# A change to a kernel

A Trainium2 kernel in raw Bass. Each change is traced through the code before it is run; then its result is given, and at the end why.

## The inputs

From the reference program:

~~~python
kernel_name = 'mk_adaln_d1_jaxref_r4_dd7f69'
_drawn_inputs = setup_inputs
def setup_inputs(seed: int=0):
    np.random.seed(seed)
    _w = jnp.asarray
    def _L0_attn_setup():
        import jax, jax.numpy as jnp
        import numpy as np
        BH = 32
        BW = 32
        key = jax.random.key(seed)
        k1, k2, k3, k4 = jax.random.split(key, 4)
        B, S, K, N = (2, 512, 1024, 1024)
        data = jax.random.normal(k1, (B, S, K), dtype=jnp.float32)
        weight = jax.random.normal(k2, (N, K), dtype=jnp.float32) * 0.02
        bias = jax.random.normal(k3, (N,), dtype=jnp.float32) * 0.02
        Nb, Kb = (N // BH, K // BW)
        block_on = jax.random.uniform(k4, (Nb, Kb)) < 0.3
        mask = jnp.repeat(jnp.repeat(block_on, BH, axis=0), BW, axis=1).astype(jnp.int32)
        return {'data': data, 'mask': mask, 'weight': weight, 'bias': bias}
    _L0_attn_in = _L0_attn_setup()
    def _L0_ffn_setup():
        import jax, jax.numpy as jnp
        import numpy as np
        D_MODEL = 1024
        D_FF = 2752
        def _dequant_matmul(x, w_int, s):
            w = w_int.astype(jnp.float32) * s
            return x @ w.T
        key = jax.random.key(seed)
        ks = jax.random.split(key, 7)
        x = jax.random.normal(ks[0], (4, 512, D_MODEL), dtype=jnp.float32)
        gate_w = jax.random.randint(ks[1], (D_FF, D_MODEL), -128, 128, dtype=jnp.int32)
        up_w = jax.random.randint(ks[2], (D_FF, D_MODEL), -128, 128, dtype=jnp.int32)
        down_w = jax.random.randint(ks[3], (D_MODEL, D_FF), -128, 128, dtype=jnp.int32)
        gate_s = jax.random.uniform(ks[4], (D_FF, 1), dtype=jnp.float32) * 0.01
        up_s = jax.random.uniform(ks[5], (D_FF, 1), dtype=jnp.float32) * 0.01
        down_s = jax.random.uniform(ks[6], (D_MODEL, 1), dtype=jnp.float32) * 0.01
        return {'x': x, 'gate_w': gate_w, 'gate_s': gate_s, 'up_w': up_w, 'up_s': up_s, 'down_w': down_w, 'down_s': down_s}
    _L0_ffn_in = _L0_ffn_setup()
    _L0_c = _w((lambda *s: np.random.randn(*s).astype(np.float32) * 0.05)(1, 1024))
    _L0_wmod = _w((lambda *s: np.random.randn(*s).astype(np.float32) * 0.05)(1024, 6 * 1024) * 1024 ** (-0.5))
    _d = {'L0_attn_data': _L0_attn_in['data'], 'L0_attn_mask': _L0_attn_in['mask'], 'L0_attn_weight': _L0_attn_in['weight'], 'L0_attn_bias': _L0_attn_in['bias'], 'L0_ffn_gate_w': _L0_ffn_in['gate_w'], 'L0_ffn_gate_s': _L0_ffn_in['gate_s'], 'L0_ffn_up_w': _L0_ffn_in['up_w'], 'L0_ffn_up_s': _L0_ffn_in['up_s'], 'L0_ffn_down_w': _L0_ffn_in['down_w'], 'L0_ffn_down_s': _L0_ffn_in['down_s'], 'L0_c': _L0_c, 'L0_wmod': _L0_wmod}
    _x0 = _d['L0_attn_data']
    _d['L0_attn_data'] = jax.random.normal(jax.random.fold_in(jax.random.key(seed), 1), (1, 2048, 1024), dtype=_x0.dtype)
    del _x0
    return _d
def setup_inputs(seed=0):
    import zlib
    import numpy as np
    out = dict(_drawn_inputs(seed))
    spreads = {}
    factors = {'L0_attn_bias': 7.937}
    for name, (base, spread) in spreads.items():
        noise = np.random.default_rng([zlib.crc32(name.encode()), seed]).standard_normal(out[name].shape)
        drawn = base * np.exp(spread * noise) if base else spread * noise
        out[name] = jnp.asarray(drawn.astype(out[name].dtype))
    for name, factor in factors.items():
        out[name] = (out[name] * factor).astype(out[name].dtype)
    return out
~~~

## The kernel

This version passes the check below. Parts that the changes do not touch are left out, as marked.

~~~python
from contextlib import ExitStack
import concourse.bass as bass
from concourse import mybir
F32 = mybir.dt.float32
F16 = mybir.dt.float16
I32 = mybir.dt.int32
ALU = mybir.AluOpType
ACT = mybir.ActivationFunctionType
AXX = mybir.AxisListType.X
P = 128
EPS = 1e-5
GATE_FLOOR = 0.25
def adaln_kernel(nc, data, mask, weight, bias, gate_w, gate_s, up_w, up_s, down_w, down_s, c_in, wmod, out):
    T, D = data.shape[1], data.shape[2]
    F = gate_w.shape[0]
    Q = 32
    A = P // Q
    KT = D // P
    KA = D // A
    NT = T // P
    H = 512
    FT = F // P
    FL = F - FT * P
    FA = FT * Q
    NF = FT + 1
    assert FL == P // 2 and NF % 2 == 0 and D == 2 * H and KA == KT * Q
    BT = H // P
    NB = T // H
    NQ = 4
    QB = D // Q // NQ
    FC = 3
    CF = FT // FC
    LO = 2048.0
    W_MAX = 128.0
    x_v = data.rearrange("o (n p) d -> (o n) p d", p=P)
    out_v = out.rearrange("o (n p) d -> (o n) p d", p=P)
    x1_d = nc.dram_tensor("x1_scratch", (NT, P, D), F32).ap()
    h_d = nc.dram_tensor("h_scratch", (NT, P, 2 * D), F16).ap()
    h_blk = h_d.rearrange("(b t) p e -> b p t e", t=BT)
    w_v = weight.rearrange("(q b j) (a k) -> q a j b k", q=NQ, j=Q, a=A)
    m_v = mask.rearrange("(q b j) (a k) -> q a j b k", q=NQ, j=Q, a=A)
# ... lines 42 to 46 left out
    with ExitStack() as ctx:
        ctx.enter_context(nc.allow_non_contiguous_dma(reason="the scales of the weights, once, 22 KB"))
        def sem(name):
            return ctx.enter_context(nc.semaphore(name))
        wgu = ctx.enter_context(nc.sbuf_tensor("wgu", [P, FT * 2 * D + D], F16))
        wgu_u = wgu[:, :].rearrange("p (u e) -> p u e", e=D)
        gbs = ctx.enter_context(nc.sbuf_tensor("gbs", [P, D], F32))
        small = ctx.enter_context(nc.sbuf_tensor("small", [P, 304], F32))
        WORK = nc.sbuf_bytes_remaining // 64 * 64
        work = ctx.enter_context(nc.sbuf_tensor("work", [P, WORK // 4], F32))
        top = [0, 0]
        def carve(phase, nbytes, dt=F32):
            o = top[phase]
            top[phase] = o + nbytes
            assert top[phase] <= WORK, (phase, top[phase], WORK)
            v = work[:, o // 4:(o + nbytes) // 4]
            return v if dt == F32 else v.bitcast(dt)
# ... lines 64 to 74 left out
        NS = 3
# ... lines 76 to 85 left out
        DC = A * CF * Q
# ... lines 87 to 89 left out
        wst = [pre[:, 2048 * k:2048 * (k + 1)] for k in range(2)]
        mst = [pre[:, 4096 + 2048 * k:4096 + 2048 * (k + 1)].bitcast(I32) for k in range(2)]
        NM = 3
        PIECE = KT * H
        mp = [pre[:, 8192 + PIECE * k:8192 + PIECE * (k + 1)] for k in range(NM)]
# ... lines 95 to 102 left out
        def cols(n):
            used[0] += n
            assert used[0] <= 304
            return small[:, used[0] - n:used[0]]
        cvec = cols(KT)
        csil = cols(KT)
        colm = cols(4 * KT)
        sgs = cols(NF)
        sus = cols(NF)
        msum = [cols(QB * KT) for _ in range(2)]
        bnst = [cols(12) for _ in range(2)]
        mv = [cols(2) for _ in range(2)]
        ve = [cols(1) for _ in range(2)]
        rstd = [cols(1) for _ in range(2)]
        mhalf = cols(1)
        eps = cols(1)
        one = cols(1)
        two = cols(1)
        bmx = cols(4)
        bma = cols(4)
        sc = cols(10)
        spare = cols(5)
        pA = ctx.enter_context(nc.psum_tensor("pA", [P, 4, H], F32))
        pB = ctx.enter_context(nc.psum_tensor("pB", [P, 4, H], F32))
        z1T, z2T = pB[:, 0:2, :], pB[:, 2:4, :]
        colp = pB[:, 2, 0:2 * KT]
        colp2 = pA[:, 3, 0:2 * KT]
        sump = pB[:, 3, 0:QB * KT]
        rowp = [pB[:, 2:4, :].rearrange("p h n -> p (h n)"),
                pB[:, 0:2, :].rearrange("p h n -> p (h n)")]
        consts_set = sem("consts_set")
        c_loaded = sem("c_loaded")
        silu_c_done = sem("silu_c_done")
        scales_loaded = sem("scales_loaded")
        bias_loaded = sem("bias_loaded")
        ds_loaded = sem("ds_loaded")
        piece_loaded = [sem(f"piece_loaded{k}") for k in range(NM)]
        dve_summed = sem("dve_summed")
        pool_summed = sem("pool_summed")
        piece_scaled = sem("piece_scaled")
        acc_used = sem("acc_used")
        cols2_copied = sem("cols2_copied")
        wm_loaded = [sem(f"wm_loaded{k}") for k in range(2)]
        mask_summed = sem("mask_summed")
        mask_total = sem("mask_total")
        mask_bits = sem("mask_bits")
        w_masked = sem("w_masked")
        w_turned = sem("w_turned")
        cols1_ready = sem("cols1_ready")
        cols2_ready = sem("cols2_ready")
        ga_ready = sem("ga_ready")
        gb_ready = sem("gb_ready")
        bounds_in = sem("bounds_in")
        bounds_out = sem("bounds_out")
        dve_step = sem("dve_step")
# ... lines 158 to 168 left out
        pair_free = sem("pair_free")
# ... lines 170 to 182 left out
        gu_done = sem("gu_done")
        silu_done = sem("silu_done")
        h2_done = sem("h2_done")
        h2hi_done = sem("h2hi_done")
        down_done = sem("down_done")
        down_read = sem("down_read")
        tmp_ready = sem("tmp_ready")
        scaled = sem("scaled")
        res_ready = sem("res_ready")
        x1_loaded = [sem(f"x1_loaded{k}") for k in range(4)]
        res_stored = [sem(f"res_stored{k}") for k in range(4)]
        PIECE_COUNT = [16 * (m // NM + 1) for m in range(12)]
        DVE_SUMMED = {0: 2, 1: 4, 2: 6, 3: 8, 4: 9, 5: 10, 6: 12, 8: 14, 10: 15}
        POOL_SUMMED = {7: 2, 9: 4, 11: 5}
        UNIT_INC = 16 * A
        ND = FC * (D // P) + 1
        primed = (h2_done, res_ready, dn_turned, dn_cast, down_read)
        PRIMED = 1
        NCONST = 12
        block = ctx.enter_context(nc.Block())
        class Tile:
            def __init__(self, j, o):
                self.j, self.o = j, o
                self.n, self.half, self.par = 2 * j + o, j + o // 2, o % 2
            def __add__(self, d):
                return Tile(self.j, self.o + d)
        LAST = NT - 1
        FIRST_LOOPED, PAIRS = 5, (NT - 8) // 2
        def static(t, lo, hi):
            return not isinstance(t.n, int) or lo <= t.n <= hi
        def each_tile(eng, step, first=0):
            for i in range(first, FIRST_LOOPED):
                step(Tile(0, i))
            with eng.Fori(0, PAIRS) as j:
                step(Tile(j, FIRST_LOOPED))
                step(Tile(j, FIRST_LOOPED + 1))
            for i in range(FIRST_LOOPED + 2 * PAIRS, NT + 1):
                step(Tile(0, i))
        def units(t):
            if static(t, 2, LAST):
                for s in range(NS):
                    r = NS * (t.o - 2) + s
                    yield s, 2 * NS * t.j + r, NS * t.j + r // 2, r % 2
            if not static(t, 0, LAST - 1) and static(t, 0, LAST):
                yield 0, NS * (NT - 2), FT, 0
        NU = 2 * FT + 1
        assert NS * (NT - 2) == 2 * FT
        def trailing(t):
            return {0: [], 1: [], 2: [], 3: [Tile(0, 0), Tile(0, 1)]}.get(t.n if isinstance(t.n, int) else None, [t + (-2)])
        def halves_of(v, h, src):
            if v in (2, 5):
                return [(acc[v][:, h * H:(h + 1) * H], src)]
            by_tile = acc[v].rearrange("p (c a i) -> p a c i", c=KT, a=A)
            return [(by_tile[:, 2 * h + k], src[:, k * KA:(k + 1) * KA].rearrange("p (c i) -> p c i", c=KT))
                    for k in range(A // 2)]
        def wait_summed(eng, m):
            if m in DVE_SUMMED:
                eng.wait_ge(dve_summed, DVE_SUMMED[m])
            else:
                eng.wait_ge(pool_summed, POOL_SUMMED[m])
        @block.sync
        def _(sp):
            def load_x(t):
                sp.dma_start(xt[t.par], x_v[t.n]).then_inc(x_loaded[t.par], 16)
            def load_piece(m):
                if m >= NM:
                    wait_summed(sp, m - NM)
                dst = mp[m % NM].rearrange("p (t n) -> p t n", t=KT)
                sp.dma_start(dst, mod_v[:, :, m * H:(m + 1) * H]).then_inc(piece_loaded[m % NM], 16)
            def load_units(t):
                for s, u, c, g in units(t):
                    if static(t, 3, NT):
                        sp.wait_ge(unit_turned, u - NS + 1)
                    dst = stg[s].rearrange("p (b k) -> p b k", b=A)
                    for a in range(A):
                        rows = slice(Q * a, Q * (a + 1))
                        if isinstance(c, int) and c == FT:
                            for gg in range(2):
                                sp.dma_start(dst[rows, 2 * gg:2 * gg + 2], gu_l[gg][a]).then_inc(unit_loaded[s], 16)
                        else:
                            sp.dma_start(dst[rows], gu_v[g][c, a]).then_inc(unit_loaded[s], 16)
            def load_quarter(q):
                if q >= 2:
                    sp.wait_ge(w_turned, q - 1)
                for a in range(A):
                    rows = slice(Q * a, Q * (a + 1))
                    sp.dma_start(mst[q % 2].rearrange("p (b k) -> p b k", b=QB)[rows], m_v[q, a])\
                      .then_inc(wm_loaded[q % 2], 16)
                    sp.dma_start(wst[q % 2].rearrange("p (b k) -> p b k", b=QB)[rows], w_v[q, a])\
                      .then_inc(wm_loaded[q % 2], 16)
            load_x(Tile(0, 0))
            load_piece(0)
            load_piece(1)
            load_x(Tile(0, 1))
            load_piece(2)
            load_piece(3)
            for q in range(NQ):
                load_quarter(q)
            load_piece(4)
            load_piece(5)
            for i in range(2):
                sp.wait_ge(x_copied, i + 1)
                sp.wait_ge(z_done[0], i + 1)
                load_x(Tile(0, i + 2))
            for m in range(6, 10):
                load_piece(m)
            def step(t):
                if static(t, 1, LAST - 3):
                    sp.wait_ge(z_done[0], t.n + 2)
                    sp.wait_ge(xg_ready, t.n + 2)
                    load_x(t + 3)
                if static(t, 1, LAST - 1):
                    load_units(t + 1)
                if isinstance(t.n, int) and t.n == 1:
                    load_piece(10)
                    load_piece(11)
            each_tile(sp, step, 1)
            sp.wait_ge(t_done[0], NT)
            sp.dma_start(ds, down_s.rearrange("n o -> o n").to_broadcast([P, D])).then_inc(ds_loaded, 16)
            def load_h(b):
                sp.dma_start(hT_in, h_blk[b].rearrange("p t e -> p t e")).then_inc(ht_loaded, 16)
# ... lines 304 to 309 left out
            def load_dn(v, dq, fq):
                sp.wait_ge(dn_turned, v + PRIMED)
                for a in range(A):
                    dst = dstg[Q * a:Q * (a + 1), 0:DC].rearrange("p (b k) -> p b k", b=A)
                    sp.dma_start(dst, dn_v[dq, fq, a]).then_inc(dn_loaded, 16)
# ... lines 315 to 322 left out
            G = 2 * BT
            def load_x1(b, g):
                if not isinstance(b, int) or b or g >= 4:
                    sp.wait_ge(res_stored[g % 4], 32 * b + 16 * (g // 4))
                sp.dma_start(io[g % 4], x1_d[BT * b + g // 2, :, (g % 2) * H:(g % 2 + 1) * H])\
                  .then_inc(x1_loaded[g % 4], 16)
            def store_block(b, last):
                for k in range(2):
                    sp.wait_ge(x1_stored[k], 16 * NT // 2)
# ... lines 332 to 351 left out
        def _(pool):
# ... lines 353 to 369 left out
            def link(*ins):
                for i in ins:
                    i.then_inc(pool_step, 1)
                steps[0] += len(ins)
                pool.wait_ge(pool_step, steps[0])
            def rstd_of(L, n):
                pool.wait_ge(mv_done[L], n + 1)
                pool.tensor_tensor(ve[L], mv[L][:, 1:2], eps, ALU.add).then_inc(ve_done[L], 1)
                pool.wait_ge(ve_done[L], n + 1)
                pool.tensor_tensor(rstd[L], ve[L], mhalf, ALU.pow).then_inc(rstd_done[L], 1)
            def add_bias(t):
                pool.wait_ge(x_loaded[t.par], 16 * t.half + 16)
                pool.tensor_tensor(xg[t.par], xt[t.par], gab, ALU.add).then_inc(xg_ready, 1)
            rstd_of(0, 0)
            pool.tensor_copy(xg[0], xt[0]).then_inc(x_copied, 1)
            rstd_of(0, 1)
            pool.tensor_copy(xg[1], xt[1]).then_inc(x_copied, 1)
            for q in range(NQ):
                pool.wait_ge(mask_bits, q + 1)
                w = wst[q % 2].rearrange("p (b i) -> p b i", i=Q)
                bits = msum[q % 2].rearrange("p (b o) -> p b o", o=1).to_broadcast([P, QB * KT, Q])
                pool.tensor_tensor(w, w, bits, ALU.mult).then_inc(w_masked, 1)
            def sum_right(v):
                pool.wait_ge(piece_scaled, v - 2)
                if v < 5:
                    pool.wait_ge(acc_used, v - 1)
                w = mp[(2 * v + 1) % NM].rearrange("p (t n) -> p t n", t=KT)
                n = KT // 2
                while n > 1:
                    link(pool.tensor_tensor(w[:, 0:n], w[:, 0:n], w[:, n:2 * n], ALU.add))
                    n //= 2
                for (dst, a), (_, b) in zip(halves_of(v, 1, w[:, 0]), halves_of(v, 1, w[:, 1])):
                    pool.tensor_tensor(dst, a, b, ALU.add).then_inc(pool_summed, 1)
            def lo_part(r):
                pool.wait_ge(hi_ready, r.n + 1)
                pool.tensor_tensor(hs[r.par][:, 1, :], hf, hs[r.par][:, 0, :], ALU.subtract).then_inc(lo_ready, 1)
                pool.wait_ge(lo_ready, r.n + 1)
                pool.dma_start(h_d[r.n], hs[r.par].rearrange("p s e -> p (s e)")).then_inc(h_stored[r.par], 16)
            def step(t):
                tile = t.n if isinstance(t.n, int) else None
                if tile == 3:
                    pool.wait_ge(bounds_in, 4)
                    pool.partition_all_reduce(bma, bmx, P, bass.bass_isa.ReduceOp.max).then_inc(bounds_out, 1)
                if static(t, 0, LAST - 2):
                    rstd_of(0, t.n + 2)
                if tile == 0:
                    pool.wait_ge(ga_ready, 1)
                    pool.wait_ge(x_copied, 2)
                    for i in range(2):
                        pool.tensor_tensor(xg[i], xg[i], gab, ALU.add).then_inc(xg_ready, 1)
                for r in trailing(t):
                    lo_part(r)
                if static(t, 0, LAST):
                    rstd_of(1, t.n)
                    pool.wait_ge(x1_ready, t.n + 1)
                if static(t, 0, LAST - 2):
                    add_bias(t + 2)
                if static(t, 0, LAST):
                    pool.dma_start(x1_d[t.n], x1[t.par]).then_inc(x1_stored[t.par], 16)
                if tile in (0, 1, 3):
                    sum_right({0: 3, 1: 4, 3: 5}[tile])
            each_tile(pool, step)
            lo_part(Tile(0, LAST))
            def finish(q, k, loaded):
                pool.wait_ge(down_read, q + 1 + PRIMED)
                pool.tensor_tensor(tmp, tmp, gbs[:, (k % 2) * H:(k % 2 + 1) * H], ALU.mult).then_inc(scaled, 1)
                pool.wait_ge(scaled, q + 1)
                pool.wait_ge(x1_loaded[k], loaded)
                pool.tensor_tensor(io[k], tmp, io[k], ALU.add).then_inc(res_ready, 1)
            pool.wait_ge(gb_ready, 1)
            with pool.Fori(0, 2 * NB) as r:
                for k in range(4):
                    finish(4 * r + k, k, 16 * r + 16)
        @block.scalar
        def _(act):
            act.wait_ge(consts_set, NCONST)
            act.dma_start(cvec, c_in.rearrange("o (p t) -> (o p) t", p=P)).then_inc(c_loaded, 16)
            act.wait_ge(c_loaded, 16)
            act.activation(csil, cvec, ACT.Silu).then_inc(silu_c_done, 1)
            wait_summed(act, 0)
            act.dma_start(gab, bias.rearrange("(o n) -> o n", o=1).to_broadcast([P, D])).then_inc(bias_loaded, 16)
            for s_in, s_col, r in ((gate_s, sgs, 0), (up_s, sus, P // 2)):
                for a in range(A):
                    src = s_in[FA * a:FA * (a + 1), :].rearrange("(c i) o -> i (c o)", i=Q)
                    act.dma_start(s_col[Q * a:Q * (a + 1), 0:FT], src).then_inc(scales_loaded, 16)
                act.dma_start(s_col[r:r + FL, FT:NF], s_in[FT * P:F, :]).then_inc(scales_loaded, 16)
            act.wait_ge(acc_used, 2)
            act.activation(colm[:, 0:KT], colp[:, 0:KT], ACT.Copy).then_inc(cols1_ready, 1)
            act.activation(colm[:, KT:2 * KT], colp[:, KT:2 * KT], ACT.Copy, bias=1.0).then_inc(cols1_ready, 1)
            act.wait_ge(cols1_ready, 2)
            def shift_scale(dst, src, L):
                for c in range(KT):
                    last = act.activation(dst[:, c, :], src[:, c, :], ACT.Identity,
                                          scale=colm[:, (2 * L + 1) * KT + c:(2 * L + 1) * KT + c + 1],
                                          bias=colm[:, 2 * L * KT + c:2 * L * KT + c + 1])
                return last
            z1T_c = z1T.rearrange("p h (c t) -> p (h c) t", t=P)
            z2T_c = z2T.rearrange("p h (c t) -> p (h c) t", t=P)
            hf_c = hf.rearrange("p (c t) -> p c t", c=KT)
            def turn_out(t):
                act.wait_ge(t_done[0], t.n + 1)
                if static(t, 2, NT):
                    act.wait_ge(attn_done, t.n - 1)
                shift_scale(hT1[t.par], z1T_c, 0).then_inc(hT1_ready, 1)
            turn_out(Tile(0, 0))
            def second_input(r):
                act.wait_ge(t_done[1], r.n + 1)
                if static(r, 1, NT):
                    act.wait_ge(lo_ready, r.n)
                shift_scale(hf_c, z2T_c, 1).then_inc(hf_ready, 1)
                act.wait_ge(hf_ready, r.n + 1)
                if static(r, 2, NT):
                    act.wait_ge(h_stored[r.par], 16 * r.half)
                act.activation(hs[r.par][:, 0, :], hf, ACT.Copy).then_inc(hi_ready, 1)
            def scale_right(v):
                m = 2 * v + 1
                act.wait_ge(piece_loaded[m % NM], PIECE_COUNT[m])
                w = mp[m % NM].rearrange("p (t n) -> p t n", t=KT)
                for t in range(KT):
                    last = act.activation(w[:, t], w[:, t], ACT.Copy, scale=csil[:, t:t + 1])
                last.then_inc(piece_scaled, 1)
            def step(t):
                tile = t.n if isinstance(t.n, int) else None
                if static(t, 0, LAST - 1):
                    turn_out(t + 1)
                if tile in (1, 2):
                    scale_right(tile + 2)
                if tile == 2:
                    act.wait_ge(w_turned, NQ)
                if tile == 3:
                    act.wait_ge(cols2_ready, 2)
                    second_input(Tile(0, 0))
                for s, u, c, g in units(t):
                    act.wait_ge(unit_turned, u + 1)
                    act.activation(wgu_u[:, 2 * c + g, :], trn[s], ACT.Copy).then_inc(unit_cast, 1)
                for r in trailing(t):
                    if tile != 3 or r.n:
                        second_input(r)
                if tile == 3:
                    scale_right(5)
                if tile == FIRST_LOOPED - 1:
                    wait_summed(act, 10)
                    wait_summed(act, 11)
            each_tile(act, step)
            def tile_out(n, c, k):
                act.wait_ge(gu_done, n + 1)
                act.wait_ge(h2_done, n + PRIMED)
                act.activation(silu, pA[:, 2 * k, :], ACT.Silu, scale=sgs[:, bass.ds(c, 1)]).then_inc(silu_done, 1)
                act.wait_ge(h2_done, n + 1 + PRIMED)
                act.activation(h2[:, 0, c, :], pA[:, 2 * k + 1, :], ACT.Copy, scale=1.0 / LO).then_inc(h2hi_done, 1)
            def last_tile_out(n):
                k, lo_h, up_h = 2 * ((NF - 1) % 2), slice(0, FL), slice(FL, P)
                act.wait_ge(gu_done, n + 1)
                act.wait_ge(h2_done, n + PRIMED)
                act.activation(silu[up_h], pA[lo_h, k, :], ACT.Silu, scale=sgs[lo_h, FT:NF]).then_inc(silu_done, 1)
                act.wait_ge(h2_done, n + 1 + PRIMED)
                act.activation(h2[lo_h, 0, FT, :], pA[up_h, k, :], ACT.Copy, scale=1.0 / LO)
                act.activation(h2[up_h, 0, FT, :], pA[up_h, k, :], ACT.Copy, scale=1.0 / LO).then_inc(h2hi_done, 1)
            def dn_out(v, dq, fq):
                act.wait_ge(dn_turned, v + 1 + PRIMED)
                dst = wd[:, CF * fq:CF * (fq + 1), bass.ds(P * dq, P)]
                act.activation(dst, dtrn[:, 0:DC].rearrange("p (c d) -> p c d", c=CF), ACT.Copy).then_inc(dn_cast, 1)
            def last_dn_out():
                act.wait_ge(dn_turned, ND + PRIMED)
                act.activation(wd[0:FL, FT, :], dtrn[0:FL, :], ACT.Copy)
                act.activation(wd[FL:P, FT, :], dtrn[FL:P, :], ACT.Copy, scale=1.0 / LO).then_inc(dn_cast, 1)
            def out_half(q, k):
                act.wait_ge(down_done, q + 1)
                act.wait_ge(res_ready, q + PRIMED)
                act.activation(tmp, pB[:, 2 * k, :], ACT.Copy).then_inc(tmp_ready, 1)
            def down_out(b):
                with act.Fori(0, BT) as ts:
                    for k in range(2):
                        out_half(2 * BT * b + 2 * ts + k, k)
# ... lines 544 to 569 left out
        def _(pe):
            def transpose(L, t):
                z, dst, taken = ((z1, z1T, hT1_ready), (z2, z2T, hf_ready))[L]
                zc = z.rearrange("p (c k) -> p c k", c=KT)
                pe.wait_ge(z_done[L], t.n + 1)
                if static(t, 1, NT):
                    pe.wait_ge(taken, t.n)
                for c in range(KT):
                    last = pe.transpose(dst[:, c // 4, (c % 4) * P:(c % 4 + 1) * P], zc[:, c], ident)
                last.then_inc(t_done[L], 1)
            def attend(t, h):
                if h == 0:
                    pe.wait_ge(hT1_ready, t.n + 1)
                    if static(t, 2, NT):
                        pe.wait_ge(pair_free, t.n - 1)
                for c in range(KT):
                    last = pe.matmul(pA[:, 2 * t.par + h, :], hT1[t.par][:, c, :], wT[:, c, h * H:(h + 1) * H],
                                     start=(c == 0), stop=(c == KT - 1))
                if h == 1:
                    last.then_inc(attn_done, 1)
            def columns(v, dst):
                for h in range(2):
                    wait_summed(pe, 2 * v + h)
                for c in range(KT):
                    last = pe.matmul(dst[:, c:c + 1], acc[v][:, P * c:P * (c + 1)], one, start=True, stop=True)
                last.then_inc(acc_used, 1)
            def gate_row(v, dst):
                for h in range(2):
                    wait_summed(pe, 2 * v + h)
                for h in range(2):
                    last = pe.matmul(dst[:, h * H:(h + 1) * H], two.to_broadcast([P, P]), acc[v][:, h * H:(h + 1) * H],
                                     start=True, stop=True)
                last.then_inc(acc_used, 1)
            def mask_total_of(q):
                pe.wait_ge(mask_summed, q + 1)
                pe.matmul(sump, blk1, msum[q % 2], start=True, stop=True).then_inc(mask_total, 1)
            pe.wait_ge(consts_set, NCONST)
            transpose(0, Tile(0, 0))
            for v in range(2):
                columns(v, colp[:, KT * v:KT * (v + 1)])
            mask_total_of(0)
            transpose(0, Tile(0, 1))
            mask_total_of(1)
            mask_total_of(2)
            pe.wait_ge(w_turned, NQ // 2)
            attend(Tile(0, 0), 0)
            mask_total_of(3)
            attend(Tile(0, 1), 0)
            pe.wait_ge(w_turned, NQ)
            attend(Tile(0, 0), 1)
            gate_row(2, rowp[0])
            transpose(0, Tile(0, 2))
            attend(Tile(0, 1), 1)
            def step(t):
                tile = t.n if isinstance(t.n, int) else None
                if static(t, 0, LAST):
                    attend(t, 0)
                if tile == 3:
                    for v in (3, 4):
                        columns(v, colp2[:, KT * (v - 3):KT * (v - 2)])
                if static(t, 0, LAST - 1):
                    transpose(0, t + 1)
                if tile == LAST:
                    gate_row(5, rowp[1])
                if tile != 3:
                    transpose(1, t + (-2))
                if tile == 3:
                    pe.wait_ge(cols2_copied, 1)
                if static(t, 0, LAST):
                    attend(t, 1)
                if tile == 3:
                    transpose(1, Tile(0, 1))
            each_tile(pe, step, 2)
            def gate_up(b, n, c, k):
                pe.wait_ge(ht_loaded, 16 * b + 16)
                pe.wait_ge(pair_free, NT + n - 1)
                for g in range(2):
                    for kc in range(KT):
                        for s in range(2):
                            last = pe.matmul(pA[:, 2 * k + g, :], wgu_u[:, 2 * c + g, P * kc:P * (kc + 1)], hT[:, s, kc],
                                             start=(kc == 0 and s == 0), stop=(kc == KT - 1 and s == 1))
                last.then_inc(gu_done, 1)
            def last_gate_up(n):
                pe.wait_ge(pair_free, NT + n - 1)
                for kc in range(KT):
                    for s in range(2):
                        last = pe.matmul(pA[:, 2 * ((NF - 1) % 2), :], wgu_u[:, 2 * FT, P * kc:P * (kc + 1)], hT[:, s, kc],
                                         start=(kc == 0 and s == 0), stop=(kc == KT - 1 and s == 1))
                last.then_inc(gu_done, 1)
            def down(b, ts, k):
                q = 2 * BT * b + 2 * ts + k
                pe.wait_ge(pair_free, NT + NF * b + FT)
                for c in range(FT):
                    for s in range(2):
                        pe.matmul(pB[:, 2 * k + s, :], h2[:, s, c, bass.ds(P * ts, P)], wd[:, c, k * H:(k + 1) * H],
                                  start=(c == 0), stop=(c == FT - 1 and s == 1))
                pe.wait_ge(pair_free, NT + NF * b + NF)
                pe.matmul(pB[:, 2 * k, :], h2[:, 0, FT, bass.ds(P * ts, P)], wd[:, FT, k * H:(k + 1) * H],
                          start=False, stop=True).then_inc(down_done, 1)
                pe.wait_ge(down_read, q + PRIMED)
# ... lines 670 to 690 left out
        def _(dve):
            steps = [0]
            def link(*ins):
                for i in ins:
                    i.then_inc(dve_step, 1)
                steps[0] += len(ins)
                dve.wait_ge(dve_step, steps[0])
            def stats(L, n, src):
                for h in range(2):
                    dve.bn_stats(bnst[L][:, 6 * h:6 * h + 6], src[:, h * H:(h + 1) * H])
                dve.drain()
                dve.bn_aggr(mv[L], bnst[L]).then_inc(mv_done[L], 1)
            def normalise(L, t):
                z, src = ((z1, xt[t.par]), (z2, x1[t.par]))[L]
                dve.wait_ge(rstd_done[L], t.n + 1)
                if static(t, 1, NT):
                    dve.wait_ge(t_done[L], t.n)
                dve.tensor_scalar(z.rearrange("p (c a i) -> p a c i", c=KT, a=A),
                                  src.rearrange("p (a c i) -> p a c i", c=KT, a=A),
                                  mv[L][:, 0:1], rstd[L], ALU.subtract, ALU.mult).then_inc(z_done[L], 1)
            def norm1(t):
                dve.wait_ge(x_loaded[t.par], 16 * t.half + 16)
                stats(0, t.n, xt[t.par])
                normalise(0, t)
            def residual(t):
                dve.wait_ge(attn_done, t.n + 1)
                if static(t, 2, NT):
                    dve.wait_ge(x1_stored[t.par], 16 * t.half)
                ps = pA[:, 2 * t.par:2 * t.par + 2, :].rearrange("p h n -> p (h n)")
                dve.tensor_tensor(x1[t.par], ps, ga, ALU.mult).then_inc(pair_free, 1)
                dve.wait_ge(pair_free, t.n + 1)
                dve.wait_ge(xg_ready, t.n + 1)
                dve.tensor_tensor(x1[t.par], x1[t.par], xg[t.par], ALU.add).then_inc(x1_ready, 1)
                dve.wait_ge(x1_ready, t.n + 1)
                stats(1, t.n, x1[t.par])
            def turn_units(t):
                for s, u, c, g in units(t):
                    dve.wait_ge(unit_loaded[s], UNIT_INC * (t.n - 1) if not (isinstance(c, int) and c == FT)
                                else UNIT_INC * (NT - 2) + 2 * UNIT_INC)
                    if static(t, 3, NT):
                        dve.wait_ge(unit_cast, u - NS + 1)
                    dve.transpose(trn[s].rearrange("p (c b i) -> p c b i", c=KT, b=A),
                                  stg[s].rearrange("p (b c i) -> p c b i", b=A, c=KT)).then_inc(unit_turned, 1)
            def clamp_gate(dst, tmp_row, src):
                link(dve.tensor_scalar(tmp_row, src, 0.0, -0.5, ALU.is_ge, ALU.add))
                link(dve.tensor_scalar(dst.bitcast(I32), src.bitcast(I32), 0x7FFFFFFF, None, ALU.bitwise_and))
                link(dve.scalar_tensor_tensor(out=dst, in0=dst, scalar=2 * GATE_FLOOR, in1=tmp_row,
                                              op0=ALU.max, op1=ALU.mult))
            def sum_half(v, h):
                m = 2 * v + h
                dve.wait_ge(piece_loaded[m % NM], PIECE_COUNT[m])
                if v in (2, 3, 4):
                    dve.wait_ge(acc_used, v - 1)
                w = mp[m % NM].rearrange("p (t n) -> p t n", t=KT)
                link(*[dve.tensor_scalar(dst, src, csil[:, 0:1], None, ALU.mult) for dst, src in halves_of(v, h, w[:, 0])])
                for t in range(1, KT):
                    sums = [dve.scalar_tensor_tensor(out=dst, in0=src, scalar=csil[:, t:t + 1], in1=dst,
                                                     op0=ALU.mult, op1=ALU.add) for dst, src in halves_of(v, h, w[:, t])]
                    if t < KT - 1:
                        link(*sums)
                for i in sums:
                    i.then_inc(dve_summed, 1)
            def mask_sums(q):
                dve.wait_ge(wm_loaded[q % 2], 2 * A * 16 * (q // 2 + 1))
                dve.tensor_reduce(msum[q % 2], mst[q % 2].rearrange("p (b i) -> p b i", i=Q), AXX, ALU.add)\
                   .then_inc(mask_summed, 1)
            dve.wait_ge(consts_set, NCONST)
            norm1(Tile(0, 0))
            norm1(Tile(0, 1))
            dve.wait_ge(silu_c_done, 1)
            for m in range(4):
                sum_half(m // 2, m % 2)
            mask_sums(0)
            for q in range(NQ):
                dve.wait_ge(mask_total, q + 1)
                dve.tensor_scalar(msum[q % 2], sump, 0.0, None, ALU.is_gt).then_inc(mask_bits, 1)
                if q + 1 < NQ:
                    mask_sums(q + 1)
                dve.wait_ge(w_masked, q + 1)
                dve.transpose(wT[:, :, QB * Q * q:QB * Q * (q + 1)].rearrange("p c (b i) -> p c b i", i=Q),
                              wst[q % 2].rearrange("p (b c i) -> p c b i", b=QB, c=KT)).then_inc(w_turned, 1)
            for h in range(2):
                sum_half(2, h)
            def gate_a():
                dve.wait_ge(acc_used, 3)
                clamp_gate(ga, x1[1], rowp[0])
                dve.wait_ge(bias_loaded, 16)
                dve.tensor_tensor(gab, gab, ga, ALU.mult).then_inc(ga_ready, 1)
                dve.wait_ge(ga_ready, 1)
            def scales():
# ... lines 781 to 783 left out
                link(dve.tensor_copy(s_b, colp2[:, 0:KT]))
                dve.tensor_scalar(one_cb, colp2[:, KT:2 * KT], 1.0, None, ALU.add).then_inc(cols2_copied, 1)
                dve.wait_ge(cols2_copied, 1)
                for k, v in enumerate((one_cb, s_b, sgs, sus)):
# ... lines 788 to 793 left out
                def power(bound, p, s, inv):
                    link(dve.tensor_scalar(bound, bound, 2.0 ** -60, 2.0 ** 60, ALU.max, ALU.min))
                    link(dve.tensor_scalar(p.bitcast(I32), bound.bitcast(I32), 0x7F800000, None, ALU.bitwise_and))
                    link(dve.tensor_scalar(s.bitcast(I32), p.bitcast(I32), -1.0, float((2 * 127 + 14) << 23),
                                           ALU.mult, ALU.add))
                    link(dve.tensor_scalar(inv, p, 2.0 ** -14, None, ALU.mult))
# ... lines 800 to 807 left out
                link(dve.tensor_scalar(sus, sus, i1, s2, ALU.mult, ALU.mult))
                dve.tensor_scalar(one_cb, one_cb, s1, None, ALU.mult).then_inc(cols2_ready, 1)
                dve.tensor_scalar(s_b, s_b, s1, None, ALU.mult).then_inc(cols2_ready, 1)
            def gate_b():
                dve.wait_ge(acc_used, 6)
                clamp_gate(gbs[:, :], sgn, rowp[1])
                dve.wait_ge(ds_loaded, 16)
                dve.scalar_tensor_tensor(out=gbs[:, :], in0=gbs[:, :], scalar=sc[:, 9:10], in1=ds,
                                         op0=ALU.mult, op1=ALU.mult).then_inc(gb_ready, 1)
            def step(t):
                tile = t.n if isinstance(t.n, int) else None
                late_units = tile in (2, 3)
                if tile == 3:
                    scales()
                if not late_units:
                    turn_units(t)
                if static(t, 0, LAST - 2):
                    norm1(t + 2)
                if tile == 0:
                    gate_a()
                if static(t, 1, NT):
                    normalise(1, t + (-1))
                if static(t, 0, LAST):
                    residual(t)
                if late_units:
                    turn_units(t)
                if tile in (0, 1, 3):
                    sum_half({0: 3, 1: 4, 3: 5}[tile], 0)
            each_tile(dve, step)
            gate_b()
            def tile_out(n, c, k):
                dve.wait_ge(silu_done, n + 1)
                up = pA[:, 2 * k + 1, :]
                dve.scalar_tensor_tensor(out=up, in0=up, scalar=sus[:, bass.ds(c, 1)], in1=silu, op0=ALU.mult, op1=ALU.mult)\
                   .then_inc(h2_done, 1)
                dve.wait_ge(h2_done, n + 1 + PRIMED)
                dve.wait_ge(h2hi_done, n + 1)
                dve.scalar_tensor_tensor(out=h2[:, 1, c, :], in0=h2[:, 0, c, :], scalar=-LO, in1=up,
                                         op0=ALU.mult, op1=ALU.add).then_inc(pair_free, 1)
            def last_tile_out(n):
                up_h = slice(FL, P)
                dve.wait_ge(silu_done, n + 1)
                up = pA[up_h, 2 * ((NF - 1) % 2), :]
                dve.scalar_tensor_tensor(out=up, in0=up, scalar=sus[up_h, FT:NF], in1=silu[up_h], op0=ALU.mult,
                                         op1=ALU.mult).then_inc(h2_done, 1)
                dve.wait_ge(h2_done, n + 1 + PRIMED)
                dve.wait_ge(h2hi_done, n + 1)
                dve.scalar_tensor_tensor(out=h2[up_h, 0, FT, :], in0=h2[up_h, 0, FT, :], scalar=-LO, in1=up,
                                         op0=ALU.mult, op1=ALU.add).then_inc(pair_free, 1)
            def turn_dn(v):
                dve.wait_ge(dn_loaded, A * 16 * (v + 1))
                dve.wait_ge(dn_cast, v + PRIMED)
                dve.transpose(dtrn[:, 0:DC].rearrange("p (c b i) -> p c b i", c=CF, b=A),
                              dstg[:, 0:DC].rearrange("p (b c i) -> p c b i", b=A, c=CF)).then_inc(dn_turned, 1)
            def down_out(b):
                with dve.Fori(0, BT) as ts:
                    for k in range(2):
                        dve.wait_ge(tmp_ready, 2 * BT * b + 2 * ts + k + 1)
                        dve.scalar_tensor_tensor(out=tmp, in0=pB[:, 2 * k + 1, :], scalar=1.0 / LO, in1=tmp,
                                                 op0=ALU.mult, op1=ALU.add).then_inc(down_read, 1)
            tile_out(0, 0, 0)
            tile_out(1, 1, 1)
# ... lines 870 to 889 left out
_INS = ['L0_attn_data', 'L0_attn_mask', 'L0_attn_weight', 'L0_attn_bias', 'L0_ffn_gate_w', 'L0_ffn_gate_s',
        'L0_ffn_up_w', 'L0_ffn_up_s', 'L0_ffn_down_w', 'L0_ffn_down_s', 'L0_c', 'L0_wmod']
def kernel(**inputs):
# ... lines 893 to 897 left out
    for name in _INS:
        a = np.ascontiguousarray(inputs[name])
        arrays[f"in_{name}"] = a
        args.append(nc.dram_tensor(f"in_{name}", a.shape, mybir.dt.from_np(a.dtype), kind="ExternalInput").ap())
    shape = np.asarray(inputs['L0_attn_data']).shape
    out = nc.dram_tensor("out_0", shape, F32, kind="ExternalOutput").ap()
# ... lines 904 to 907 left out
~~~

## The check

Each version is built for the chip and then run in the instruction-level simulator with its race detector on. The run must end, and the outputs must be finite and agree with the reference within bounds. A version can fail by a data race, a semaphore race, a deadlock, NaN or inf, wrong values, a read of memory that it has not written, or a refusal by the build. The simulator fills memory that was never written with NaN and refuses most reads of bytes that still belong to an earlier tile. The race detector takes semaphore waits and drains, with what follows from them, as order. Queue order serves between TensorE's matmuls and transposes, except in the row-tile case below; on another engine it does not order a compute instruction's write after an earlier compute instruction's read, whatever the distance. It also counts as data races, when nothing orders them, two engines on one PSUM bank and 32-partition quadrant, reads included; two matmuls from different row tiles of one tiling mode into one bank and quadrant; and two Pool instructions in which different Q7 cores both read or both write the same 16 partitions, the cores being counted from each operand's start partition. A wait on an engine's compute instruction covers its earlier compute instructions. Most reads of SBUF or PSUM bytes last written under another tensor's name are refused, padding included.

## Change 1, to the kernel above

~~~diff
--- before.py
+++ after.py
@@ -126,7 +126,7 @@
         pB = ctx.enter_context(nc.psum_tensor("pB", [P, 4, H], F32))
         z1T, z2T = pB[:, 0:2, :], pB[:, 2:4, :]
         colp = pB[:, 2, 0:2 * KT]
-        colp2 = pA[:, 3, 0:2 * KT]
+        colp2 = pA[:, 1, 0:2 * KT]
         sump = pB[:, 3, 0:QB * KT]
         rowp = [pB[:, 2:4, :].rearrange("p h n -> p (h n)"),
                 pB[:, 0:2, :].rearrange("p h n -> p (h n)")]
@@ -142,7 +142,8 @@
         piece_scaled = sem("piece_scaled")
         acc_used = sem("acc_used")
         cols2_copied = sem("cols2_copied")
-        wm_loaded = [sem(f"wm_loaded{k}") for k in range(2)]
+        m_loaded = [sem(f"m_loaded{k}") for k in range(2)]
+        w_loaded = [sem(f"w_loaded{k}") for k in range(2)]
         mask_summed = sem("mask_summed")
         mask_total = sem("mask_total")
         mask_bits = sem("mask_bits")
@@ -192,8 +193,8 @@
         x1_loaded = [sem(f"x1_loaded{k}") for k in range(4)]
         res_stored = [sem(f"res_stored{k}") for k in range(4)]
         PIECE_COUNT = [16 * (m // NM + 1) for m in range(12)]
-        DVE_SUMMED = {0: 2, 1: 4, 2: 6, 3: 8, 4: 9, 5: 10, 6: 12, 8: 14, 10: 15}
-        POOL_SUMMED = {7: 2, 9: 4, 11: 5}
+        DVE_SUMMED = {0: 2, 2: 4, 3: 6, 4: 7, 5: 8, 6: 10, 8: 12, 10: 13}
+        POOL_SUMMED = {1: 2, 7: 4, 9: 6, 11: 7}
         UNIT_INC = 16 * A
         ND = FC * (D // P) + 1
         primed = (h2_done, res_ready, dn_turned, dn_cast, down_read)
@@ -228,7 +229,7 @@
         NU = 2 * FT + 1
         assert NS * (NT - 2) == 2 * FT
         def trailing(t):
-            return {0: [], 1: [], 2: [], 3: [Tile(0, 0), Tile(0, 1)]}.get(t.n if isinstance(t.n, int) else None, [t + (-2)])
+            return {0: [], 1: [], 2: [], 3: [Tile(0, 0)], 4: [Tile(0, 1), Tile(0, 2)]}.get(t.n if isinstance(t.n, int) else None, [t + (-2)])
         def halves_of(v, h, src):
             if v in (2, 5):
                 return [(acc[v][:, h * H:(h + 1) * H], src)]
@@ -263,13 +264,17 @@
                             sp.dma_start(dst[rows], gu_v[g][c, a]).then_inc(unit_loaded[s], 16)
             def load_quarter(q):
                 if q >= 2:
+                    sp.wait_ge(mask_summed, q - 1)
+                for a in range(A):
+                    rows = slice(Q * a, Q * (a + 1))
+                    sp.dma_start(mst[q % 2].rearrange("p (b k) -> p b k", b=QB)[rows], m_v[q, a])\
+                      .then_inc(m_loaded[q % 2], 16)
+                if q >= 2:
                     sp.wait_ge(w_turned, q - 1)
                 for a in range(A):
                     rows = slice(Q * a, Q * (a + 1))
-                    sp.dma_start(mst[q % 2].rearrange("p (b k) -> p b k", b=QB)[rows], m_v[q, a])\
-                      .then_inc(wm_loaded[q % 2], 16)
                     sp.dma_start(wst[q % 2].rearrange("p (b k) -> p b k", b=QB)[rows], w_v[q, a])\
-                      .then_inc(wm_loaded[q % 2], 16)
+                      .then_inc(w_loaded[q % 2], 16)
             load_x(Tile(0, 0))
             load_piece(0)
             load_piece(1)
@@ -384,14 +389,9 @@
             pool.tensor_copy(xg[0], xt[0]).then_inc(x_copied, 1)
             rstd_of(0, 1)
             pool.tensor_copy(xg[1], xt[1]).then_inc(x_copied, 1)
-            for q in range(NQ):
-                pool.wait_ge(mask_bits, q + 1)
-                w = wst[q % 2].rearrange("p (b i) -> p b i", i=Q)
-                bits = msum[q % 2].rearrange("p (b o) -> p b o", o=1).to_broadcast([P, QB * KT, Q])
-                pool.tensor_tensor(w, w, bits, ALU.mult).then_inc(w_masked, 1)
             def sum_right(v):
-                pool.wait_ge(piece_scaled, v - 2)
-                if v < 5:
+                pool.wait_ge(piece_scaled, {0: 1, 3: 2, 4: 3, 5: 4}[v])
+                if v in (3, 4):
                     pool.wait_ge(acc_used, v - 1)
                 w = mp[(2 * v + 1) % NM].rearrange("p (t n) -> p t n", t=KT)
                 n = KT // 2
@@ -400,6 +400,13 @@
                     n //= 2
                 for (dst, a), (_, b) in zip(halves_of(v, 1, w[:, 0]), halves_of(v, 1, w[:, 1])):
                     pool.tensor_tensor(dst, a, b, ALU.add).then_inc(pool_summed, 1)
+            sum_right(0)
+            for q in range(NQ):
+                pool.wait_ge(mask_bits, q + 1)
+                pool.wait_ge(w_loaded[q % 2], A * 16 * (q // 2 + 1))
+                w = wst[q % 2].rearrange("p (b i) -> p b i", i=Q)
+                bits = msum[q % 2].rearrange("p (b o) -> p b o", o=1).to_broadcast([P, QB * KT, Q])
+                pool.tensor_tensor(w, w, bits, ALU.mult).then_inc(w_masked, 1)
             def lo_part(r):
                 pool.wait_ge(hi_ready, r.n + 1)
                 pool.tensor_tensor(hs[r.par][:, 1, :], hf, hs[r.par][:, 0, :], ALU.subtract).then_inc(lo_ready, 1)
@@ -446,6 +453,14 @@
             act.dma_start(cvec, c_in.rearrange("o (p t) -> (o p) t", p=P)).then_inc(c_loaded, 16)
             act.wait_ge(c_loaded, 16)
             act.activation(csil, cvec, ACT.Silu).then_inc(silu_c_done, 1)
+            def scale_right(v):
+                m = 2 * v + 1
+                act.wait_ge(piece_loaded[m % NM], PIECE_COUNT[m])
+                w = mp[m % NM].rearrange("p (t n) -> p t n", t=KT)
+                for t in range(KT):
+                    last = act.activation(w[:, t], w[:, t], ACT.Copy, scale=csil[:, t:t + 1])
+                last.then_inc(piece_scaled, 1)
+            scale_right(0)
             wait_summed(act, 0)
             act.dma_start(gab, bias.rearrange("(o n) -> o n", o=1).to_broadcast([P, D])).then_inc(bias_loaded, 16)
             for s_in, s_col, r in ((gate_s, sgs, 0), (up_s, sus, P // 2)):
@@ -481,13 +496,6 @@
                 if static(r, 2, NT):
                     act.wait_ge(h_stored[r.par], 16 * r.half)
                 act.activation(hs[r.par][:, 0, :], hf, ACT.Copy).then_inc(hi_ready, 1)
-            def scale_right(v):
-                m = 2 * v + 1
-                act.wait_ge(piece_loaded[m % NM], PIECE_COUNT[m])
-                w = mp[m % NM].rearrange("p (t n) -> p t n", t=KT)
-                for t in range(KT):
-                    last = act.activation(w[:, t], w[:, t], ACT.Copy, scale=csil[:, t:t + 1])
-                last.then_inc(piece_scaled, 1)
             def step(t):
                 tile = t.n if isinstance(t.n, int) else None
                 if static(t, 0, LAST - 1):
@@ -498,13 +506,11 @@
                     act.wait_ge(w_turned, NQ)
                 if tile == 3:
                     act.wait_ge(cols2_ready, 2)
-                    second_input(Tile(0, 0))
                 for s, u, c, g in units(t):
                     act.wait_ge(unit_turned, u + 1)
                     act.activation(wgu_u[:, 2 * c + g, :], trn[s], ACT.Copy).then_inc(unit_cast, 1)
                 for r in trailing(t):
-                    if tile != 3 or r.n:
-                        second_input(r)
+                    second_input(r)
                 if tile == 3:
                     scale_right(5)
                 if tile == FIRST_LOOPED - 1:
@@ -624,21 +630,24 @@
                 tile = t.n if isinstance(t.n, int) else None
                 if static(t, 0, LAST):
                     attend(t, 0)
-                if tile == 3:
-                    for v in (3, 4):
-                        columns(v, colp2[:, KT * (v - 3):KT * (v - 2)])
                 if static(t, 0, LAST - 1):
                     transpose(0, t + 1)
                 if tile == LAST:
                     gate_row(5, rowp[1])
-                if tile != 3:
+                if tile == 4:
+                    transpose(1, Tile(0, 1))
+                elif tile != 3:
                     transpose(1, t + (-2))
-                if tile == 3:
+                if tile == 4:
                     pe.wait_ge(cols2_copied, 1)
                 if static(t, 0, LAST):
                     attend(t, 1)
                 if tile == 3:
-                    transpose(1, Tile(0, 1))
+                    pe.wait_ge(pair_free, 3)
+                    for v in (3, 4):
+                        columns(v, colp2[:, KT * (v - 3):KT * (v - 2)])
+                if tile == 4:
+                    transpose(1, Tile(0, 2))
             each_tile(pe, step, 2)
             def gate_up(b, n, c, k):
                 pe.wait_ge(ht_loaded, 16 * b + 16)
@@ -751,15 +760,16 @@
                 for i in sums:
                     i.then_inc(dve_summed, 1)
             def mask_sums(q):
-                dve.wait_ge(wm_loaded[q % 2], 2 * A * 16 * (q // 2 + 1))
+                dve.wait_ge(m_loaded[q % 2], A * 16 * (q // 2 + 1))
                 dve.tensor_reduce(msum[q % 2], mst[q % 2].rearrange("p (b i) -> p b i", i=Q), AXX, ALU.add)\
                    .then_inc(mask_summed, 1)
             dve.wait_ge(consts_set, NCONST)
             norm1(Tile(0, 0))
+            dve.wait_ge(silu_c_done, 1)
+            sum_half(0, 0)
             norm1(Tile(0, 1))
-            dve.wait_ge(silu_c_done, 1)
-            for m in range(4):
-                sum_half(m // 2, m % 2)
+            for h in range(2):
+                sum_half(1, h)
             mask_sums(0)
             for q in range(NQ):
                 dve.wait_ge(mask_total, q + 1)
~~~

### Trace

1. The diff, in order.
 - `colp2` moves from pA bank 3 to pA bank 1.
 - `wm_loaded` is split into `m_loaded` and `w_loaded`, two of each.
 - `DVE_SUMMED` and `POOL_SUMMED` are recounted, with piece 1 now on Pool.
 - `trailing` becomes 3: [0] and 4: [1, 2].
 - `load_quarter` loads the mask after `mask_summed` and the weight after `w_turned`.
 - Pool: `sum_right(0)` is added and the mask loop moves behind it with a `w_loaded` wait; the `piece_scaled` thresholds come from a table.
 - ACT: `scale_right` is defined earlier and `scale_right(0)` added; `second_input(Tile(0, 0))` no longer precedes the units of tile 3.
 - PE: `columns` for v = 3, 4 moves to the end of step 3, behind `pair_free >= 3`; `transpose(1, 1)` moves to step 4, and `transpose(1, 2)` ends step 4.
 - DVE: `mask_sums` waits on `m_loaded`; `sum_half(0, 0)` comes before `norm1(1)`; piece 1 is dropped.

2. Summation counts. DVE finishes m = 0, 2, 3 with two increments each (2, 4, 6), m = 4, 5 with one each (7, 8), m = 6 and 8 with two (10, 12), and m = 10 with one (13). Pool finishes m = 1, 7, 9 with two each (2, 4, 6) and m = 11 with one (7). Both tables match. `piece_scaled` runs v = 0, 3, 4, 5 to 1, 2, 3, 4, which is the Pool table.

3. Can `sum_right(0)` read unscaled or missing data? ACT waits `piece_loaded[1] >= 16`, scales eight slices of `mp[1]` after `csil`, and increments on the last. Pool halves 8 to 4 to 2 with a `link` wait each time, then adds slices 0 and 1 into `acc[0]` half 1. DVE writes half 0, so the outputs are disjoint. ACT reads `csil` right after its own write with no wait on `silu_c_done`: `scale_right(0)` waits only on `piece_loaded[1]`. In the old code a later ACT wait (`wait_summed(act, 0)`) followed from DVE having waited for `silu_c_done`. Now `act.activation(csil, ...)` is followed by `scale=csil[:, t:t + 1]` on the same engine. The Trainium skill's VectorE page reports that a ScalarE accumulator output used as the next op's `scale` is read stale without a semaphore. The `piece_loaded` wait concerns a DMA that does not depend on `csil`, so it does not order this pair. This is a genuine unordered read after write on `csil`, if the detector does not count queue order on ACT for that direction. The check's wording says that waits and drains are order and that queue order serves only between TensorE instructions.

4. Mask quarters. At q = 2, SP waits `mask_summed >= 1`, so the reduction that read `mst[0]` is done, and then `w_turned >= 1` protects `wst[0]`. Each quarter posts 4 × 16 = 64 on each semaphore. DVE and Pool wait 64 for q = 0, 1 and 128 for q = 2, 3. The DVE transpose of `wst` waits `w_masked`, behind Pool's `w_loaded` wait. The split holds.

5. PSUM bank 1. `attend(2, 1)` writes it and `residual(2)` reads it, raising `pair_free` to 3. PE waits for 3 before `columns` writes there. The next overwriter is `attend(4, 1)`, behind `cols2_copied >= 1`. DVE reads both column groups before that copy's completion. No collision appears; the exact entry wait in `scales` is among the left-out lines.

6. Does PE reach `columns` in step 3? `attend(3, 0)` needs `hT1_ready >= 4` and `pair_free >= 2`. `transpose(0, 4)` needs `z_done[0] >= 5`, from `norm1(4)` in DVE step 2. `attend(3, 1)` has no wait. `pair_free >= 3` comes in DVE step 2. Pieces 6 to 9 come from DVE and Pool steps 0 and 1, with ACT scaling in steps 1 and 2. So `columns` runs, and `scales()` can finish and set `cols2_ready` to 2.

7. DVE step 3 after `scales()`. `late_units` is true, so `turn_units(3)` is held until after `residual(3)`. `norm1(5)` needs `rstd_done[0] >= 6` from Pool step 3 and `t_done[0] >= 5`, both reachable. Next is `normalise(1, t + (-1))`, which is tile 2, with `dve.wait_ge(t_done[L], t.n)`, that is `t_done[1] >= 2`. Who supplies the second increment? `transpose(1, 0)` in PE step 2 gives 1. The second is `transpose(1, Tile(0, 1))`, now in PE step 4.

8. That transpose executes `pe.wait_ge(taken, t.n)` with `taken = hf_ready`, so `hf_ready >= 1`. The only printed increment of `hf_ready` is `shift_scale(hf_c, z2T_c, 1).then_inc(hf_ready, 1)` in `second_input`, and `primed` does not hold it. The first call is `second_input(Tile(0, 0))`.

9. Where does ACT make that call? In step 3 it does `turn_out(4)`, waits `cols2_ready >= 2`, then enters `for s, u, c, g in units(t)`. For tile 3, r = 3 × 1 + 0, so u = 3 and the wait is `unit_turned >= 4`. Only afterwards does `trailing(t)`, now [Tile 0], call `second_input`. DVE step 2 turned u = 0, 1, 2, so `unit_turned` stands at 3. The fourth increment comes from `turn_units(3)`, which DVE issues after `normalise(1, 2)`.

10. The loop closes. DVE waits for `t_done[1] >= 2`, PE for `hf_ready >= 1`, and ACT for `unit_turned >= 4`, which only DVE's later `turn_units(3)` can supply. Before the diff, `second_input(Tile(0, 0))` stood ahead of the units and broke this ring. Timing cannot avoid it, since every link is fixed by program order on its engine.

11. Remaining places. Pool step 3 waits for `hi_ready >= 1` in `lo_part(0)` and is caught behind the same ring. SP waits on `unit_turned` for later units and stops too. `transpose(1, 2)` in PE step 4 is never reached.

12. Weighing. The ring of step 10 is certain on every schedule. The `csil` pair of step 3 is a competing concern: it is met earlier, but ACT's write and read are several instructions of one engine apart from nothing but a DMA wait, and whether the detector reports it is the less sure point. The build should accept the operands, since nothing new is illegal. The forecast is a hang in tile 3 among DVE, PE and ACT, with a data race on `csil` as the second candidate.

Verdict before the run: it deadlocks (chance of passing: 2 in 100).

### Result

The version failed with a data race.

~~~text
RaceCondition: Single-core race (core 0)
READ(small) without proper synchronization with prior op WRITE(small) which is Activation instruction #2, but this READ is only synchronized with Activation instructions through #0.
Prior Instruction I-968 : ACT Activation wait:S[c_loaded]>=16 out=[dt.float32@small_set+8:[[304, 128], [1, 8]]] in=[dt.float32@small_set:[[304, 128], [1, 8]], 0, 1, 0] func=ActivationFunctionType.Silu  update:S[silu_c_done]++1
Current Instruction I-970 : ACT Activation wait:S[piece_loaded1]>=16 out=[dt.float32@wgu_set+12288:[[22016, 128], [1, 512]]] in=[dt.float32@wgu_set+12288:[[22016, 128], [1, 512]], 0, dt.float32@small_set+8:[[304, 128], [1, 1]], 0] func=ActivationFunctionType.Copy 
~~~

## Trying a fix

Step 3 found it: I-970 is the first slice of `scale_right(0)` reading `csil` behind only `piece_loaded1`; I-968 wrote it and raises `silu_c_done`. ACT needs that wait. The ring of steps 7 to 10 stands behind it, so `second_input(Tile(0, 0))` must again precede tile 3's units.

~~~diff
--- before.py
+++ after.py
@@ -461,4 +461,5 @@
                     last = act.activation(w[:, t], w[:, t], ACT.Copy, scale=csil[:, t:t + 1])
                 last.then_inc(piece_scaled, 1)
+            act.wait_ge(silu_c_done, 1)
             scale_right(0)
             wait_summed(act, 0)
@@ -507,9 +508,11 @@
                 if tile == 3:
                     act.wait_ge(cols2_ready, 2)
+                    second_input(Tile(0, 0))
                 for s, u, c, g in units(t):
                     act.wait_ge(unit_turned, u + 1)
                     act.activation(wgu_u[:, 2 * c + g, :], trn[s], ACT.Copy).then_inc(unit_cast, 1)
                 for r in trailing(t):
-                    second_input(r)
+                    if tile != 3 or r.n:
+                        second_input(r)
                 if tile == 3:
                     scale_right(5)
~~~

`silu_c_done` completes before any slice reads `csil`. In tile 3 `hf_ready` reaches 1 before ACT waits for `unit_turned >= 4`, so PE can turn tile 1 and DVE passes `t_done[1] >= 2`. Tile 0 still runs once, and tiles 1 and 2 follow in step 4, with `lo_ready` supplied by Pool. The remaining risk is the left-out start of `scales` and aliases of left-out buffers, such as `gab` with the pieces; the counts agree. Chance of passing: 82 in 100.

The patched version passed the check.

The run confirms the repair as a whole; it was not run on a chip. `act.wait_ge(silu_c_done, 1)` cures the race. No run showed the hang or tested the second hunk alone, though the printed waits close that ring without it. That hunk gives up placing tile 0's `second_input` behind tile 3's units. Moving DVE's `turn_units(3)` ahead of `normalise(1, 2)` is another place, not run.

## Why change 1 failed

By the check, ACT queue order alone does not order this read after write; a drain, or a wait that follows from the writer's completion, must stand between. Before the change, `wait_summed(act, 0)` stood ahead of the first ACT reader, `scale_right(3)`, and DVE reaches that count only after its own `silu_c_done` wait. For the hang, a wait's supplier must not stand behind that wait in the ring.

On a chip, the Trainium skill's VectorE page ("The DRAIN you can't avoid") measured stale reads of a ScalarE accumulator output used as the next op's `scale`. This is the main output, with a DMA wait in between that may usually hide the gap without guaranteeing it. Harm here is unclear and not run.

The trace in hindsight. Step 3 found the pair. Step 12 then ranked it below the hang because "whether the detector reports it is the less sure point", and called the two "several instructions of one engine apart". In the printed code the first read is the very next activation. The check counts semaphore waits and drains as order and grants queue order only to TensorE instructions, though for other engines it spells out only the write after an earlier read. The pair is met at the start of ACT's stream, long before tile 3.

Steps 7 to 10 recount correctly. The hang is a second fault by the printed code, but no run showed it: the race ended the first run, and the patched version mends both. The counts of steps 2 and 4 stand.

To carry over. When a change moves a reader up, or removes a wait ahead of it, and its writer is on the same engine, not TensorE, check that a drain or a wait that follows from the writer's own completion still stands between them, however far apart they are; a wait on an unrelated DMA does not count. Rank two certain faults by where they fall in execution.
